# A change to a kernel

A Trainium2 kernel in raw Bass. Each change is traced through the code before it is run; then its result is given, and at the end why.

## The inputs

The reference program's inputs, by name, type and shape:

~~~text
x: float32 [16, 256, 512]
ctx_1024: float32 [16, 256, 512]
g_xattn: float32 [1]
g_ffn: float32 [1]
L0_xattn_Wq: float32 [512, 512]
L0_xattn_Wkv: float32 [512, 1024]
L0_ffn_gate_w: float32 [512, 8]
L0_ffn_gate_b: float32 [8]
L0_ffn_w1: float32 [8, 512, 512]
L0_ffn_b1: float32 [8, 512]
L0_ffn_w2: float32 [8, 512, 512]
L0_ffn_b2: float32 [8, 512]
L0_ffn_w3: float32 [8, 512, 512]
L0_ffn_b3: float32 [8, 512]
~~~

## The kernel

This version passes the check below. Parts that the changes do not touch are left out, as marked.

~~~python
from contextlib import ExitStack
import numpy as np
import concourse.bass as bass
from concourse import mybir
F32 = mybir.dt.float32
F32R = mybir.dt.float32r
I32 = mybir.dt.int32
U32 = mybir.dt.uint32
BF16 = mybir.dt.bfloat16
ALU = mybir.AluOpType
ACT = mybir.ActivationFunctionType
AX_X = mybir.AxisListType.X
P = 128
B, S, D, E = 16, 256, 512, 8
TOK = B * S
TOPK = 2
DC = D // P
RC = S // P
TILE = 352
CHUNKS = [(a, min(P, TILE - a)) for a in range(0, TILE, P)]
TH = len(CHUNKS)
EXPERTS_OWN = (TH * D + DC * D + 3 * DC * TILE) * 4 + 224
TILES_MAX = -(-TOK // TILE)
NT_MIN = -(-TOK * TOPK // TILE)
NT = (TOK * TOPK + E * (TILE - 1)) // TILE
REGION = TILES_MAX * TILE
NSLOT = E * REGION
GLO = 32
EPS = 1e-5
SCALE = 1.0 / float(np.sqrt(D))
def need(eng, sem, value):
    if not isinstance(value, int) or value > 0:
        eng.wait_ge(sem, value)
def exists(m, count):
    return not isinstance(m, int) or 0 <= m < count
# ... lines 36 to 47 left out
QB = 32
NQ = P // QB
BY_BLOCKS = 4
KNOWN = B - 4
EARLY = 8
# ... lines 53 to 61 left out
def flamingo_block(nc, x, x_t, ctx_t, g_xattn, g_ffn, wq_t, wk_t, wv, gate_w, gate_b,
# ... lines 63 to 67 left out
    rows_dram = nc.dram_tensor("rows_dram", (TILE, D), F32).ap()
# ... lines 69 to 71 left out
    with ExitStack() as ctx:
        def sem(name):
            return ctx.enter_context(nc.semaphore(name))
        def alloc(stack, name, shape, dt):
            return stack.enter_context(nc.sbuf_tensor(name, shape, dt))
        ident = alloc(ctx, "ident", [P, P], F32)
        tri = alloc(ctx, "tri", [P, P], F32)
        ident_half = alloc(ctx, "ident_half", [P, P], BF16)
        tri_half = alloc(ctx, "tri_half", [P, P], BF16)
        ones_half = alloc(ctx, "ones_half", [P, P], BF16)
        tg_attn = alloc(ctx, "tg_attn", [P, 1], F32)
        tg_ffn = alloc(ctx, "tg_ffn", [P, 1], F32)
        g_raw = alloc(ctx, "g_raw", [P, 2], F32)
        wq_mean = alloc(ctx, "wq_mean", [P, DC, 2], F32)
        iota_i = alloc(ctx, "iota_i", [P, E], I32)
# ... lines 87 to 92 stand in the diff
        tokall = alloc(ctx, "tokall", [P, B * RC], U32)
        base = alloc(ctx, "base", [P, RC, E], F32)
        table = alloc(ctx, "table", [P, NT, 2], I32)
        extra = alloc(ctx, "extra", [P, 1], I32)
        tile_onehot = alloc(ctx, "tile_onehot", [P, E, NT], F32)
        part = alloc(ctx, "part", [P, DC], F32)
        v_add = alloc(ctx, "v_add", [P, E, DC], F32)
        v_sum = alloc(ctx, "v_sum", [P, E, DC], F32)
        ind24 = alloc(ctx, "ind24", [3 * E, TOK], BF16)
        with ExitStack() as tmp:
            alloc(tmp, "x_head_room", [P, 2 * RC * D], F32)
            wq_raw = alloc(tmp, "wq_raw", [P, DC, D], F32)
            wk_raw = alloc(tmp, "wk_raw", [P, DC, D], F32)
# ... lines 106 to 108 left out
            wk_hi = alloc(tmp, "wk_hi", [P, DC, D], F32R)
            wk_lo = alloc(tmp, "wk_lo", [P, DC, D], F32R)
        x_all = alloc(ctx, "x_all", [P, B, RC, D], F32)
        with ExitStack() as ph:
# ... lines 113 to 136 left out
            gb = alloc(ph, "gb", [E, 1], F32)
# ... lines 138 to 145 left out
            nbias = alloc(ph, "nbias", [P, RC], F32)
            ssum = alloc(ph, "ssum", [P, RC], F32)
            rsum = alloc(ph, "rsum", [P, RC], F32)
# ... lines 149 to 162 stand in the diff
            prod = alloc(ph, "prod", [P, RC, TOPK, E], F32)
# ... lines 164 to 171 stand in the diff
            le = alloc(ph, "le", [P, NT, E - 1], F32)
            lep = alloc(ph, "lep", [P, NT, E - 1], F32)
# ... lines 174 to 181 stand in the diff
        with ExitStack() as ph:
            w_raw = [alloc(ph, f"w_raw{n}", [P, DC, D], F32) for n in range(2)]
            w_hi0 = alloc(ph, "w_hi0", [P, DC, D], F32R)
# ... lines 185 to 189 left out
            wb = alloc(ph, "wb", [P, TILE, 2], F32)
            et_hi = alloc(ph, "et_hi", [P, DC, TILE], F32R)
            et_lo = alloc(ph, "et_lo", [P, DC, TILE], F32R)
            alloc(ph, "xt_rest", [P, (3 * DC * S + RC * S - 2 * TILE - 2 * DC * TILE)], F32)
# ... lines 194 to 198 left out
            bias = [alloc(ph, f"bias{n}", [P, DC], F32) for n in range(3)]
# ... lines 200 to 214 left out
        bank = [ctx.enter_context(nc.psum_tensor(f"bank{n}", [P, 512], F32)) for n in range(8)]
# ... lines 216 to 233 left out
        R_LOGIT_LOW = bR[GLO:GLO + E, 0:S]
        R_IND = bR[0:3 * E, 0:S]
        R_PROB = bR[:, 256:256 + RC * E]
# ... lines 237 to 240 left out
        s_conv = sem("s_conv")
# ... lines 242 to 247 left out
        s_wk_in = [sem(f"s_wk_in{n}") for n in range(DC)]
        s_wv_in = sem("s_wv_in")
        s_wq_hi, s_wk_hi, s_wv_hi, s_gw_hi = sem("s_wq_hi"), sem("s_wk_hi"), sem("s_wv_hi"), sem("s_gw_hi")
# ... lines 251 to 262 left out
        v_done, v_his, v_los = sem("v_done"), sem("v_his"), sem("v_los")
        pv_done, coef_ready, x2_done, xn2_out = sem("pv_done"), sem("coef_ready"), sem("x2_done"), sem("xn2_out")
# ... lines 265 to 270 stand in the diff
        w_in = [sem(f"w_in{n}") for n in range(3)]
        b_in = [sem(f"b_in{n}") for n in range(3)]
# ... lines 273 to 277 left out
        l_done = [sem(f"l_done{n}") for n in range(3)]
        relu_done = [sem(f"relu_done{n}") for n in range(2)]
# ... lines 280 to 292 stand in the diff
        def sends_by_end(n):
            return sum(1 for m in range(B) if buf(m, m % 2) == n)
# ... lines 295 to 302 left out
        def tiles_in_use(eng):
            eng.wait_ge(table_step, NTAB)
# ... lines 305 to 311 left out
        def _(sp):
            for n in range(DC):
                sp.dma_start(wq_raw[:, n], wq_t[:, n]).then_inc(s_wq_in[n], 16)
                sp.dma_start(wk_raw[:, n], wk_t[:, n]).then_inc(s_wk_in[n], 16)
# ... lines 316 to 318 left out
            sp.dma_start(g_raw[:, 0:1], g_xattn.rearrange("(a n) -> a n", a=1).broadcast_to([P, 1])).then_inc(s_small, 16)
            sp.dma_start(g_raw[:, 1:2], g_ffn.rearrange("(a n) -> a n", a=1).broadcast_to([P, 1])).then_inc(s_small, 16)
            sp.dma_start(gw_raw[:], gate_w).then_inc(s_small, 16)
            sp.dma_start(gb[:], gate_b.rearrange("(e n) -> e n", n=1)).then_inc(s_small, 16)
# ... lines 323 to 331 left out
            def batch(b, parity):
                if exists(b + 1, B) and not (isinstance(b, int) and b + 1 == 0):
                    need(sp, c_los, b + 1)
                    sp.dma_start(c_raw[:], ctx_t[b + 1] if isinstance(b, int) else
                                 ctx_t[bass.ds(b + 1, 1)].rearrange("a p c s -> (a p) c s")).then_inc(c_in, 16)
# ... lines 337 to 345 left out
                if exists(b + 2, B) and not (isinstance(b, int) and b + 2 == 0):
                    need(sp, xt_los, b + 2)
                    sp.dma_start(xt_raw[:], x_t[b + 2] if isinstance(b, int) else
                                 x_t[bass.ds(b + 2, 1)].rearrange("a p c s -> (a p) c s")).then_inc(xt_in, 16)
            batch(-2, 0)
            pipeline(sp, batch, *BATCHES)
            def load_w(n, m):
# ... lines 353 to 355 left out
                def load():
# ... lines 357 to 359 left out
                    else:
                        for q in range(NQ):
                            rows = w_dram[0][bass.ds(e, 1), :, q].rearrange("a (i k) d -> i (a k) d", k=DC)
                            sp.dma_start(w_raw[0][q * QB:(q + 1) * QB], rows).then_inc(w_in[0], 16)
# ... lines 364 to 380 left out
            def load_idx(m):
# ... lines 382 to 384 left out
                for c, (first, rows) in enumerate(CHUNKS):
                    sp.dma_start(idx[0:rows, c], slot_pair[bass.ds(r + first, rows)]).then_inc(idx_in, 16)
# ... lines 387 to 393 left out
            sp.wait_ge(early_step, NEARLY)
            for n in range(2):
                sp.wait_ge(pair_sent[n], 16 * RC * TOPK * KNOWN // 2)
# ... lines 397 to 416 left out
            def store_rows(m):
# ... lines 418 to 423 left out
                sp.dma_start(rows_dram[full * P:], xg[0:TILE - full * P, full]).then_inc(rows_out, 16)
            def load_quarters(m):
# ... lines 426 to 429 left out
                for q in range(NQ):
                    rows = rows_dram[:, q * P:(q + 1) * P].rearrange("(g b) d -> b g d", b=QB)
                    sp.dma_start(xq[q * QB:(q + 1) * QB], rows).then_inc(xq_in, 16)
# ... lines 433 to 454 left out
            for n in range(NSEND):
                sp.wait_ge(pair_sent[n], 16 * RC * TOPK * sends_by_end(n))
# ... lines 457 to 463 left out
        def _(pool):
# ... lines 465 to 475 left out
            pool.iota(iota_i[:], pattern=[[1, E]], base=0, channel_multiplier=0).then_inc(s_iota, 1)
            pool.iota(ebase_i[:], pattern=[[REGION, E]], base=0, channel_multiplier=0).then_inc(s_iota, 1)
            pool.iota(jidx_i[:], pattern=[[1, NT]], base=0, channel_multiplier=0).then_inc(s_iota, 1)
            pool.iota(tokall[:].rearrange("p (b c) -> p b c", c=RC), pattern=[[S, B], [1, RC]], base=0, channel_multiplier=RC).then_inc(s_iota, 1)
            pool.wait_ge(s_pool_const, 5)
            def inverse_deviation(mv, rn, done, m):
                wait_alone(pool, "pool")
                pool.tensor_scalar(rn[:, 0, :], mv[:, :, 1], EPS, None, ALU.add).then_inc(done, 1)
# ... lines 484 to 487 left out
            def norm1_scale(m):
# ... lines 489 to 491 left out
                pool.tensor_scalar(rn1[:, 2, :], rn1[:, 1, :], SCALE, None, ALU.mult).then_inc(ln1_small, 1)
                pool.tensor_scalar(rn1[:, 3, :], rn1[:, 1, :], -SCALE, None, ALU.mult).then_inc(ln1_small, 1)
            def norm2_scale(m):
# ... lines 495 to 497 left out
                pool.tensor_scalar(rn2[:, 2, :], mv2[:, :, 0], -1.0, None, ALU.mult).then_inc(ln2_small, 1)
                pool.wait_ge(ln2_small, 4 * m + 3)
                pool.tensor_tensor(rn2[:, 3, :], rn2[:, 2, :], rn2[:, 1, :], ALU.mult).then_inc(ln2_small, 1)
            def context_low(m):
                need(pool, c_his, m + 1)
                pool.tensor_tensor(c_lo[:], c_raw[:], c_hi[:].bitcast(F32), ALU.subtract).then_inc(c_los, 1)
# ... lines 504 to 525 left out
            def gather(m):
# ... lines 527 to 534 left out
                rows = xn2_dram[0:KNOWN * S] if isinstance(m, int) and m < EARLY else xn2_dram
# ... lines 536 to 539 left out
            def h_low(n, m):
                if n == 1 and isinstance(m, int) and m == 0:
                    pool.wait_ge(gate_done, B)
                    pool.wait_ge(xn2_out, 16 * B)
                for k in range(2):
                    pool.wait_ge(h_his[n], 2 * m + k + 1)
                    pool.tensor_tensor(h_lo[n][:, 2 * k:2 * k + 2], h[:, 2 * k:2 * k + 2],
                                       h_hi[n][:, 2 * k:2 * k + 2].bitcast(F32), ALU.subtract).then_inc(h_los[n], 1)
            for n in range(DC):
                pool.wait_ge(s_wk_hi, n + 1)
# ... lines 550 to 570 left out
            for n in filter(by_pool, range(B * RC)):
                pool.wait_ge(res_copied, pool_rows(n + 1))
                row = x_all[:, n // RC, n % RC]
                pool.tensor_tensor(row, v_rows[:, (n // 4) % 2], row, ALU.add).then_inc(res_pool, 1)
        @block.scalar
        def _(act):
            def exp(m):
                need(act, nbias_ready, 2 * (m + 1))
                need(act, tp_done, m)
                for c in range(RC):
                    act.activation(pexp[:, c], bS[:, c * S:(c + 1) * S], ACT.Exp, bias=nbias[:, c:c + 1],
                                   scale=rn1[:, 2, c:c + 1], accum_out=ssum[:, c:c + 1]).then_inc(exp_done, 1)
            def xt_high(m):
                act.wait_ge(xt_in, 16 * (m + 1))
                need(act, qa_done, 2 * m)
                act.activation(by_row(xt_hi), by_token(xt_raw), ACT.Copy).then_inc(xt_his, 1)
            def v_high(m):
                need(act, pv_done, 2 * m)
                for k in range(RC):
                    need(act, v_done, 2 * m + k + 1)
                    act.activation(v_hi[:, k], bV[k][:], ACT.Copy).then_inc(v_his, 1)
            def context_high(m):
                need(act, c_in, 16 * (m + 1))
                need(act, v_done, 2 * m)
                act.activation(c_hi[:], c_raw[:], ACT.Copy).then_inc(c_his, 1)
            def pt_high(m):
                need(act, tp_done, m + 1)
                act.activation(pt_hi[:], bS[:].rearrange("p (c s) -> p c s", c=RC), ACT.Copy).then_inc(pt_his, 1)
            def gt_high(m):
                need(act, gate_done, m)
                for k in range(2):
                    need(act, tg_done, 2 * m + k + 1)
                    act.activation(gt_hi[:, 2 * k:2 * k + 2], gate_banks(m)[k][:].rearrange("p (c s) -> p c s", c=2),
                                   ACT.Copy).then_inc(gt_his, 1)
            def qa_high(m):
                need(act, sc_done, m)
                if isinstance(m, int) and m == 0:
                    for n in range(DC):
                        act.wait_ge(qa_done, n // 2 + 1)
                        copied = act.activation(qa_hi[:, n], first_qa[n][:, 0:S], ACT.Copy)
                        if n % 2 == 1:
                            copied.then_inc(qa_his, 1)
                    return
                for k in range(2):
# ... lines 615 to 623 stand in the diff
                need(act, tg_done, 2 * m)
                need(act, xn2_out, 16 * m)
                for c in range(RC):
                    act.activation(xn2[:, c], x_all[:, bass.ds(m, 1), c].rearrange("p a d -> p (a d)"),
                                   ACT.Identity, bias=rn2[:, 3, c:c + 1], scale=rn2[:, 1, c:c + 1]
                                   ).then_inc(xn2_ready, 1)
            def batch(b, parity):
                if exists(b, B):
                    exp(b)
                if exists(b - 1, B):
                    norm2(b - 1)
                if exists(b, B):
                    v_high(b)
                if exists(b + 1, B) and not (isinstance(b, int) and b == BATCHES[0]):
                    context_high(b + 1)
                if exists(b, B):
# ... lines 640 to 656 stand in the diff
                act.wait_ge(a_mm, n + 1)
                act.activation(a_hi[:, n], bA[n][:], ACT.Copy).then_inc(a_his, 1)
            act.wait_ge(s_wv_in, 16)
            act.activation(wv_hi[:], wv_raw[:], ACT.Copy).then_inc(s_wv_hi, 1)
# ... lines 661 to 664 left out
            act.activation(gw[:, :, 0:E], gw_raw[:], ACT.Copy).then_inc(s_gw_hi, 1)
            pipeline(act, batch, *BATCHES)
            def split_w(n, m):
                act.wait_ge(w_in[n], W_IN[n] * (m + 1))
                need(act, l_done[n], 2 * m)
                act.activation(w_hi[n][:], w_raw[n][:], ACT.Copy).then_inc(w_his[n], 1)
            def relu_half(n, m, k):
# ... lines 672 to 676 left out
                for oc in range(2 * k, 2 * k + 2):
                    act.activation(h[:, oc], layer_banks(n, m)[oc][:, 0:TILE], ACT.Relu,
                                   bias=bias[n][:, oc:oc + 1]).then_inc(relu_done[n], 1)
                need(act, l_done[n + 1], 2 * m)
                if n == 1 and isinstance(m, int) and m == 0:
                    act.wait_ge(gate_done, B)
                act.wait_ge(relu_done[n], DC * m + 2 * k + 2)
                act.activation(h_hi[n][:, 2 * k:2 * k + 2], h[:, 2 * k:2 * k + 2], ACT.Copy).then_inc(h_his[n], 1)
# ... lines 685 to 688 left out
            def et_high(m, chunks=range(TH)):
                need(act, l_done[0], 2 * m)
                if not isinstance(m, int):
                    act.wait_ge(et_ready, m - BY_BLOCKS + 1)
                    act.activation(et_hi[:], et[:], ACT.Copy).then_inc(et_his, TH)
                    return
                for c in chunks:
                    a, n = CHUNKS[c]
                    act.wait_ge(te_done, TH * m + c + 1)
                    act.activation(et_hi[:, :, a:a + n], row_banks(m)[c][:, 0:DC * n].rearrange("p (c s) -> p c s", c=DC),
                                   ACT.Copy).then_inc(et_his, 1)
            exp(B - 1)
            norm2(B - 2)
# ... lines 702 to 710 stand in the diff
            relu_half(0, 0, 0)
# ... lines 712 to 726 stand in the diff
                    relu(1, j)
                if has_tile(1, left):
# ... lines 729 to 736 left out
            act.activation(v24[:, D // 2:], bank[1][0:3 * E, 0:D // 2], ACT.Copy).then_inc(v24_ready, 1)
            for n in filter(by_pool, range(B * RC)):
                act.wait_ge(o_done, n + 1)
                need(act, res_pool, pool_rows(n) - 1)
                act.activation(v_rows[:, (n // 4) % 2], bank[n % 8][:], ACT.Copy).then_inc(res_copied, 1)
        @block.vector
        def _(dve):
# ... lines 744 to 747 left out
            dve.tensor_copy(iota_e[:], iota_i[:]).then_inc(s_conv, 1)
            dve.tensor_copy(ebase[:], ebase_i[:]).then_inc(s_conv, 1)
            dve.tensor_copy(jidx[:], jidx_i[:]).then_inc(s_conv, 1)
            dve.tensor_copy(base[:, 0], ebase_i[:]).then_inc(s_conv, 1)
            dve.tensor_scalar(thr[:], jidx_i[:, 0:TILES_MAX], float(TILE), None, ALU.mult).then_inc(s_conv, 1)
            dve.memset(gw[:].bitcast(F32), 0.0).then_inc(s_gw_zero, 1)
# ... lines 754 to 759 stand in the diff
                    dve.bn_stats(st[:, c], x_all[:, bass.ds(src_batch, 1), c].rearrange("p a d -> p (a d)")
                                 ).then_inc(bn_step, 1)
# ... lines 762 to 765 left out
            def low(dst, src, hi, done):
                dve.tensor_tensor(dst, src, hi.bitcast(F32), ALU.subtract).then_inc(done, 1)
            def two(bk):
                return bk[:].rearrange("p (c s) -> p c s", c=2)
            def exp_bias(m):
# ... lines 771 to 775 left out
                dve.tensor_tensor(nbias[:], smax[:], rn1[:, 3, :], ALU.mult).then_inc(nbias_ready, 1)
# ... lines 777 to 789 left out
            def gt_low(m):
                for k in range(2):
                    need(dve, gt_his, 2 * m + k + 1)
                    low(gt_lo[:, 2 * k:2 * k + 2], two(gate_banks(m)[k]), gt_hi[:, 2 * k:2 * k + 2], gt_los)
# ... lines 794 to 811 stand in the diff
                both = pair[:, k].rearrange("p (c k) a -> p c k a", c=RC)
                dve.tensor_copy(both[:, :, :, 0], tokall[:, bass.ds(m * RC, RC)].unsqueeze(2).broadcast_to([P, RC, TOPK])
                                ).then_inc(slot_step, 1)
                dve.tensor_copy(both[:, :, :, 1].bitcast(F32), top[:, :, 0:TOPK]).then_inc(slot_step, 1)
            def qa_low(m):
                if isinstance(m, int) and m == 0:
                    for n in range(DC):
                        dve.wait_ge(qa_his, n // 2 + 1)
                        rest = dve.tensor_tensor(qa_lo[:, n], first_qa[n][:, 0:S], qa_hi[:, n].bitcast(F32), ALU.subtract)
                        if n % 2 == 1:
                            rest.then_inc(qa_los, 1)
                    return
                for k in range(2):
# ... lines 825 to 841 stand in the diff
                dve.reciprocal(rsum[:], ssum[:]).then_inc(coef_ready, 1)
                dve.wait_ge(coef_ready, 2 * m + 1)
                dve.tensor_scalar(coef[:], rsum[:], tg_attn[:, 0:1], None, ALU.mult).then_inc(coef_ready, 1)
                dve.wait_ge(coef_ready, 2 * m + 2)
                for c in range(RC):
                    row = x_all[:, bass.ds(m, 1), c].rearrange("p a d -> p (a d)")
                    need(dve, pv_done, 2 * m + c + 1)
                    dve.scalar_tensor_tensor(out=row, in0=bV[c][:], scalar=coef[:, c:c + 1], in1=row,
                                             op0=ALU.mult, op1=ALU.add).then_inc(x2_done, 1)
                dve.wait_ge(x2_done, 2 * m + 2)
                need(dve, ln2_small, 4 * m)
# ... lines 853 to 875 stand in the diff
                if exists(b, B):
                    exp_bias(b)
                if isinstance(b, int) and b == KNOWN + 2:
                    early_table()
                if exists(b - 2, B):
                    two_best(b - 2)
                if exists(b + 1, B):
# ... lines 883 to 885 left out
                if exists(b, B):
# ... lines 887 to 895 left out
                if exists(b, B):
# ... lines 897 to 901 left out
            def tile_list(do, first, n, passed):
                do(dve.tensor_tensor_scan(cum[:], onesE[:], ntile[:], 0.0, ALU.mult, ALU.add))
                do(dve.tensor_tensor(le[:, 0:n], cum[:, 0:E - 1].unsqueeze(1).broadcast_to([P, n, E - 1]),
                                     jidx[:, 0:n].unsqueeze(2).broadcast_to([P, n, E - 1]), ALU.is_le))
                do(dve.tensor_reduce(tile_e[:, first:first + n], le[:, 0:n], AX_X, ALU.add))
# ... lines 907 to 934 stand in the diff
                step = [0]
                def do(ins):
                    link(ins, table_step, step)
                do(dve.tensor_reduce(before[:], tile_onehot[:, :, 0:EARLY], AX_X, ALU.add))
                count_tiles(do, ntile_all[:], 1)
# ... lines 940 to 946 stand in the diff
                if first_norm:
                    seconds = m - 1 if not isinstance(m, int) else max(0, m - 1)
# ... lines 949 to 951 left out
            def wq_minus_mean(n):
                dve.wait_ge(s_wq_in[n], 16)
                dve.tensor_reduce(wq_mean[:, n, 0:1], wq_raw[:, n], AX_X, ALU.add).then_inc(s_wq_sum, 1)
                dve.wait_ge(s_wq_sum, n + 1)
                dve.tensor_scalar(wq_mean[:, n, 1:2], wq_mean[:, n, 0:1], -1.0 / D, None, ALU.mult).then_inc(s_wq_mean, 1)
# ... lines 957 to 980 left out
            def et_low(m, chunks=range(TH)):
                if not isinstance(m, int):
                    dve.wait_ge(et_his, TH * (m + 1))
                    dve.tensor_tensor(et_lo[:], et[:], et_hi[:].bitcast(F32), ALU.subtract).then_inc(et_los, TH)
                    return
                for c in chunks:
                    a, n = CHUNKS[c]
                    dve.wait_ge(et_his, TH * m + c + 1)
                    low(et_lo[:, :, a:a + n], row_banks(m)[c][:, 0:DC * n].rearrange("p (c s) -> p c s", c=DC),
                        et_hi[:, :, a:a + n], et_los)
# ... lines 991 to 994 left out
            def weights_of(m):
                dve.wait_ge(b_in[2], 16 * (m + 1))
                dve.wait_ge(wb_in, 16 * (m + 1))
                dve.tensor_scalar(nb3[:], bias[2][:], -1.0, None, ALU.mult).then_inc(wsum_step, 1)
                dve.tensor_reduce(wsum[:], wb[:, :, 1], AX_X, ALU.add).then_inc(wsum_step, 1)
            def weighted_sum(m, last=False):
                dve.wait_ge(wsum_step, 2 * m + 2)
                for oc in range(DC):
# ... lines 1003 to 1007 left out
                    dve.scalar_tensor_tensor(out=z, in0=z, scalar=nb3[:, oc:oc + 1], in1=wb[:, :, 1],
                                             op0=ALU.max, op1=ALU.mult,
                                             accum_out=acc[:, oc:oc + 1]).then_inc(tail_small, 1)
                    dve.wait_ge(tail_small, DC * m + oc + 1)
                need(dve, v_acc, 2 * m)
                dve.scalar_tensor_tensor(out=part[:], in0=bias[2][:], scalar=wsum[:, 0:1], in1=acc[:],
                                         op0=ALU.mult, op1=ALU.add).then_inc(part_done, 1)
# ... lines 1015 to 1019 left out
                dve.tensor_tensor(v_sum[:], v_sum[:], v_add[:], ALU.add).then_inc(v_acc, 1)
# ... lines 1021 to 1043 left out
            et_low(2)
            slots(B - 1, (B - 1) % 2)
            weights_of(0)
            weighted_sum(0)
# ... lines 1048 to 1055 stand in the diff
                if has_tile(0, left):
                    w_low(2, j)
                    h_rest(1, j)
# ... lines 1059 to 1073 left out
            dve.tensor_scalar(v3[:, :, 0], v_all, tg_ffn[:, 0:1], None, ALU.mult).then_inc(v_step, 1)
            dve.wait_ge(v_step, 2)
            dve.scalar_tensor_tensor(out=vs_rest[:], in0=v_all, scalar=tg_ffn[:, 0:1], in1=v3[:, :, 0],
                                     op0=ALU.mult, op1=ALU.subtract).then_inc(v_step, 1)
# ... lines 1078 to 1080 left out
            dve.tensor_tensor(v3[:, :, 2], vs_rest[:], v3[:, :, 1], ALU.subtract).then_inc(v_step, 1)
            dve.wait_ge(vt_done, 1)
            dve.tensor_copy(v24[:, 0:D // 2], bank[0][0:3 * E, 0:D // 2]).then_inc(v24_ready, 1)
            for n in range(B * RC):
                if not by_pool(n):
                    dve.wait_ge(o_done, n + 1)
                    row = x_all[:, n // RC, n % RC]
                    dve.tensor_tensor(row, bank[n % 8][:], row, ALU.add).then_inc(res_dve, 1)
        @block.tensor
        def _(pe):
# ... lines 1091 to 1113 left out
            for c in range(DC):
                pe.wait_ge(s_wq_hi, c + 1)
                pe.wait_ge(s_wk_hi, c + 1)
# ... lines 1117 to 1120 left out
                for n in range(DC):
                    rows = slice(n * P, (n + 1) * P)
# ... lines 1123 to 1151 left out
            def ranks(m):
# ... lines 1153 to 1159 left out
                last.then_inc(rank_done, 1)
# ... lines 1161 to 1173 left out
            def x_times_a(m):
                need(pe, xt_los, m + 1)
                if isinstance(m, int) and m == 0:
                    for c in range(DC):
                        pe.wait_ge(a_los, c + 1)
                        for n in range(DC):
                            rows = slice(n * P, (n + 1) * P)
                            out = first_qa[n][:, 0:S]
                            pe.matmul(out, a_hi[:, c, rows], xt_hi[:, c], start=(c == 0), stop=False)
                            pe.matmul(out, a_hi[:, c, rows], xt_lo[:, c], start=False, stop=False)
                            last = pe.matmul(out, a_lo[:, c, rows], xt_hi[:, c], start=False, stop=(c == DC - 1))
# ... lines 1185 to 1188 left out
                for n in range(DC):
                    split_product(bQ[n // 2][:, (n % 2) * S:(n % 2 + 1) * S], cols(a_hi, a_lo, n * P, P),
                                  cols(xt_hi, xt_lo, 0, S), qa_done if n % 2 == 1 else None)
            def gate_logits(m):
# ... lines 1193 to 1199 stand in the diff
                for i in range(1, DC):
                    last = pe.matmul(bR[0:GLO + E, 0:S], gw[:, i], gt_hi[:, i], start=False, stop=(i == DC - 1))
                last.then_inc(gate_done, 1)
# ... lines 1203 to 1257 left out
            def layer2_first():
                need(pe, w_los[1], 1)
                for k in range(2):
                    need(pe, h_los[0], k + 1)
                    for oc in range(2):
                        z = layer_banks(1, 0)[oc][:, 0:TILE]
                        rows = slice(oc * P, (oc + 1) * P)
                        for i in range(2 * k, 2 * k + 2):
                            pe.matmul(z, w_hi[1][:, i, rows], h_hi[0][:, i], start=(i == 0), stop=False)
                            pe.matmul(z, w_hi[1][:, i, rows], h_lo[0][:, i], start=False, stop=False)
                            last = pe.matmul(z, w_lo[1][:, i, rows], h_hi[0][:, i], start=False, stop=(i == DC - 1))
                last.then_inc(l_done[1], 1)
            def layer2_half(m, k, left=AHEAD + 1):
# ... lines 1271 to 1274 left out
                        need(pe, et_los, TH * (m + 2))
                    need(pe, relu_done[1], DC * m)
# ... lines 1277 to 1283 stand in the diff
                need(pe, h_los[1], 2 * (m + 1))
                need(pe, relu_done[0], DC * (m + 1) + (3 if k == 0 and isinstance(m, int) and m == 0 else 2 + 2 * k))
                layer_half(2, m, k)
            def layer3_by_parts(m):
                need(pe, w_los[2], m + 1)
                need(pe, part_done, m)
                for k in range(2):
                    need(pe, h_los[1], 2 * m + k + 1)
                    for oc in range(DC):
                        z = layer_banks(2, m)[oc][:, 0:TILE]
                        rows = slice(oc * P, (oc + 1) * P)
# ... lines 1295 to 1377 left out
def kernel(x, ctx_1024, g_xattn, g_ffn, L0_xattn_Wq, L0_xattn_Wkv, L0_ffn_gate_w, L0_ffn_gate_b,
# ... lines 1379 to 1403 left out
    xn2_dram = nc.dram_tensor("xn2_dram", (TOK, D), F32).ap()
# ... lines 1405 to 1409 left out
~~~

## The check

Each version is built for the chip and then run in the instruction-level simulator with its race detector on. The run must end, and the outputs must be finite and agree with the reference within bounds. A version can fail by a data race, a semaphore race, a deadlock, NaN or inf, wrong values, a read of memory that it has not written, or a refusal by the build. The simulator fills memory that was never written with NaN and refuses most reads of bytes that still belong to an earlier tile. The race detector takes semaphore waits and drains, with what follows from them, as order. Queue order serves between TensorE's matmuls and transposes, except in the row-tile case below; on another engine it does not order a compute instruction's write after an earlier compute instruction's read, whatever the distance. It also counts as data races, when nothing orders them, two engines on one PSUM bank and 32-partition quadrant, reads included; two matmuls from different row tiles of one tiling mode into one bank and quadrant; and two Pool instructions in which different Q7 cores both read or both write the same 16 partitions, the cores being counted from each operand's start partition. A wait on an engine's compute instruction covers its earlier compute instructions. Most reads of SBUF or PSUM bytes last written under another tensor's name are refused, padding included.

## Change 1, to the kernel above

~~~diff
--- before.py
+++ after.py
@@ -87,6 +87,8 @@
         ebase_i = alloc(ctx, "ebase_i", [P, E], I32)
         jidx_i = alloc(ctx, "jidx_i", [P, NT], I32)
         thr = alloc(ctx, "thr", [P, TILES_MAX], F32)
+        thr_e = alloc(ctx, "thr_e", [P, 2, E, TILES_MAX], F32)
+        first_row = alloc(ctx, "first_row", [P, NT], F32)
         iota_e = alloc(ctx, "iota_e", [P, E], F32)
         ebase = alloc(ctx, "ebase", [P, E], F32)
         jidx = alloc(ctx, "jidx", [P, NT], F32)
@@ -149,14 +151,12 @@
             coef = alloc(ph, "coef", [P, RC], F32)
             logit_low = alloc(ph, "logit_low", [E, S], F32)
             logit = alloc(ph, "logit", [E, S], F32)
-            gmax = alloc(ph, "gmax", [E, 2], F32)
+            gmax = alloc(ph, "gmax", [E, 1], F32)
             gexp = alloc(ph, "gexp", [E, S], F32)
             gsum = alloc(ph, "gsum", [E, 2], F32)
             probs = alloc(ph, "probs", [E, S], F32)
-            pr = alloc(ph, "pr", [P, RC, E], F32)
             top = alloc(ph, "top", [P, RC, E], F32)
             topi = alloc(ph, "topi", [P, RC, E], U32)
-            topf = alloc(ph, "topf", [P, RC, TOPK], F32)
             oh = alloc(ph, "oh", [P, RC, TOPK, E], F32)
             ind3 = alloc(ph, "ind3", [P, RC, 3, E], BF16)
             full = alloc(ph, "full", [P, RC, E], F32)
@@ -164,8 +164,6 @@
             pos = alloc(ph, "pos", [P, RC, TOPK], F32)
             slot_u = alloc(ph, "slot_u", [P, NSEND, RC * TOPK], U32)
             pair = alloc(ph, "pair", [P, NSEND, RC * TOPK, 2], U32)
-            cnt = alloc(ph, "cnt", [P, E], F32)
-            cnt_low = alloc(ph, "cnt_low", [P, E], F32)
             ntile = alloc(ph, "ntile", [P, E], F32)
             cum = alloc(ph, "cum", [P, E], F32)
             onesE = alloc(ph, "onesE", [P, E], F32)
@@ -174,8 +172,7 @@
             tile_e = alloc(ph, "tile_e", [P, NT], F32)
             tile_prev = alloc(ph, "tile_prev", [P, NT], F32)
             row1 = alloc(ph, "row1", [P, NT], F32)
-            row2 = alloc(ph, "row2", [P, NT], F32)
-            row3 = alloc(ph, "row3", [P, NT], F32)
+            row2 = alloc(ph, "row2", [P, 1], F32)
             before = alloc(ph, "before", [P, E], F32)
             ntile_all = alloc(ph, "ntile_all", [P, E], F32)
             passed = alloc(ph, "passed", [P, E - 1], F32)
@@ -265,6 +262,7 @@
         tg_done, gt_his, gt_los = sem("tg_done"), sem("gt_his"), sem("gt_los")
         gate_done, gmax_ready, gexp_done, probs_ready = sem("gate_done"), sem("gmax_ready"), sem("gexp_done"), sem("probs_ready")
         pt8_done, top_step, rank_done, slot_step = sem("pt8_done"), sem("top_step"), sem("rank_done"), sem("slot_step")
+        ind24_done = sem("ind24_done")
         pair_sent = [sem(f"pair_sent{n}") for n in range(NSEND)]
         v_acc = sem("v_acc")
         early_step, table_step = sem("early_step"), sem("table_step")
@@ -280,13 +278,14 @@
         h_his = [sem(f"h_his{n}") for n in range(2)]
         h_los = [sem(f"h_los{n}") for n in range(2)]
         bn_step, gate_step = sem("bn_step"), sem("gate_step")
+        gate_low_done = sem("gate_low_done")
         tail_small, wsum_step, part_done = sem("tail_small"), sem("wsum_step"), sem("part_done")
         v_step, vt_done, v24_ready = sem("v_step"), sem("vt_done"), sem("v24_ready")
         last_done = sem("last_done")
         o_done, out_sent = sem("o_done"), sem("out_sent")
         res_dve, res_copied, res_pool = sem("res_dve"), sem("res_copied"), sem("res_pool")
-        NTOP, NSTEP = 8, 9
-        NEARLY, NTAB = 15, 20
+        NTOP, NSTEP = 6, 8
+        NEARLY, NTAB = 11, 17
         waited = {name: sem(f"waited_{name}") for name in ("sp", "act", "pool", "dve", "pe")}
         def buf(m, parity):
             return m - KNOWN + 1 if isinstance(m, int) and m > KNOWN else parity
@@ -615,9 +614,15 @@
                     need(act, qa_done, 2 * m + k + 1)
                     act.activation(qa_hi[:, 2 * k:2 * k + 2], bQ[k][:].rearrange("p (c s) -> p c s", c=2),
                                    ACT.Copy).then_inc(qa_his, 1)
+            def indicators(m):
+                act.wait_ge(rank_done, m + 1)
+                act.activation(ind24[:, bass.ds(m * S, S)], R_IND, ACT.Copy).then_inc(ind24_done, 1)
+            def gate_low(m):
+                act.wait_ge(gate_done, m + 1)
+                act.activation(logit_low[:], R_LOGIT_LOW, ACT.Identity, bias=gb[:, 0:1]).then_inc(gate_low_done, 1)
             def gate_exp(m):
-                need(act, gmax_ready, 2 * (m + 1))
-                act.activation(gexp[:], logit[:], ACT.Exp, bias=gmax[:, 1:2], accum_out=gsum[:, 0:1]
+                need(act, gmax_ready, m + 1)
+                act.activation(gexp[:], logit[:], ACT.Exp, bias=gmax[:, 0:1], accum_out=gsum[:, 0:1]
                                ).then_inc(gexp_done, 1)
             def norm2(m):
                 need(act, ln2_small, 4 * (m + 1))
@@ -640,17 +645,20 @@
                     pt_high(b)
                 if exists(b - 1, B):
                     gt_high(b - 1)
+                if exists(b - 2, B):
+                    indicators(b - 2)
                 if exists(b + 1, B):
                     qa_high(b + 1)
                 if exists(b - 1, B):
+                    gate_low(b - 1)
                     gate_exp(b - 1)
                 if exists(b + 2, B):
                     xt_high(b + 2)
             for n in range(DC):
+                act.wait_ge(s_wk_in[n], 16)
+                act.activation(wk_hi[:, n], wk_raw[:, n], ACT.Copy).then_inc(s_wk_hi, 1)
                 act.wait_ge(s_wq_mean, n + 1)
                 act.activation(wq_hi[:, n], wq_raw[:, n], ACT.Identity, bias=wq_mean[:, n, 1:2]).then_inc(s_wq_hi, 1)
-                act.wait_ge(s_wk_in[n], 16)
-                act.activation(wk_hi[:, n], wk_raw[:, n], ACT.Copy).then_inc(s_wk_hi, 1)
             xt_high(0)
             context_high(0)
             for n in range(DC):
@@ -702,9 +710,11 @@
             v_high(B - 1)
             pt_high(B - 1)
             gt_high(B - 2)
+            indicators(B - 3)
             et_high(0, range(2))
             split_w(0, 0)
             et_high(0, range(2, TH))
+            gate_low(B - 2)
             gate_exp(B - 2)
             split_w(1, 0)
             act.wait_ge(b_in[0], 16)
@@ -712,15 +722,18 @@
             relu_half(0, 0, 1)
             norm2(B - 1)
             et_high(1)
+            indicators(B - 2)
             split_w(0, 1)
             gt_high(B - 1)
             split_w(2, 0)
             relu(1, 0)
             split_w(1, 1)
+            gate_low(B - 1)
             gate_exp(B - 1)
             relu(0, 1)
             split_w(0, 2)
             et_high(2)
+            indicators(B - 1)
             def tile(j, left):
                 if has_tile(0, left):
                     split_w(2, j)
@@ -754,6 +767,12 @@
             dve.memset(v_sum[:], 0.0).then_inc(v_step, 1)
             dve.wait_ge(v_step, 1)
             dve.wait_ge(s_conv, 5)
+            for n, less in enumerate((TILE, 1)):
+                dve.scalar_tensor_tensor(out=thr_e[:, n], in0=thr[:].unsqueeze(1).broadcast_to([P, E, TILES_MAX]),
+                                         scalar=float(less), in1=ebase[:].unsqueeze(2).broadcast_to([P, E, TILES_MAX]),
+                                         op0=ALU.add, op1=ALU.add).then_inc(s_conv, 1)
+            dve.tensor_scalar(first_row[:], jidx[:], float(TILE), None, ALU.mult).then_inc(s_conv, 1)
+            dve.wait_ge(s_conv, 8)
             def stats(src_batch, st, mv, done, step_sem_base):
                 wait_alone(dve, "dve")
                 for c in range(RC):
@@ -794,18 +813,17 @@
             def slots(m, parity):
                 k = buf(m, parity)
                 dve.wait_ge(rank_done, m + 1)
-                dve.tensor_copy(ind24[:, bass.ds(m * S, S)], R_IND).then_inc(slot_step, 1)
                 dve.tensor_tensor(base[:, 1], base[:, 0], R_TOT[:, 0:E], ALU.add).then_inc(slot_step, 1)
-                dve.wait_ge(slot_step, NSTEP * m + 2)
+                dve.wait_ge(slot_step, NSTEP * m + 1)
                 dve.tensor_tensor(full[:].rearrange("p c e -> p (c e)"), R_RANK,
                                   base[:].rearrange("p c e -> p (c e)"), ALU.add).then_inc(slot_step, 1)
-                dve.wait_ge(slot_step, NSTEP * m + 3)
+                dve.wait_ge(slot_step, NSTEP * m + 2)
                 dve.tensor_tensor(base[:, 0], base[:, 1], R_TOT[:, E:2 * E], ALU.add).then_inc(slot_step, 1)
                 dve.tensor_tensor(prod[:], oh[:], full[:].unsqueeze(2).broadcast_to([P, RC, TOPK, E]), ALU.mult
                                   ).then_inc(slot_step, 1)
+                dve.wait_ge(slot_step, NSTEP * m + 4)
+                dve.tensor_reduce(pos[:], prod[:], AX_X, ALU.add).then_inc(slot_step, 1)
                 dve.wait_ge(slot_step, NSTEP * m + 5)
-                dve.tensor_reduce(pos[:], prod[:], AX_X, ALU.add).then_inc(slot_step, 1)
-                dve.wait_ge(slot_step, NSTEP * m + 6)
                 if k < 2:
                     need(dve, pair_sent[k], 16 * RC * TOPK // 2 * (m - parity))
                 dve.tensor_copy(slot_u[:, k], pos[:].rearrange("p c k -> p (c k)")).then_inc(slot_step, 1)
@@ -825,17 +843,13 @@
                     need(dve, qa_his, 2 * m + k + 1)
                     low(qa_lo[:, 2 * k:2 * k + 2], two(bQ[k]), qa_hi[:, 2 * k:2 * k + 2], qa_los)
             def gate_softmax(m):
-                need(dve, gate_done, m + 1)
-                dve.tensor_scalar(logit_low[:], R_LOGIT_LOW, gb[:, 0:1], None, ALU.add).then_inc(gate_step, 1)
-                dve.wait_ge(gate_step, 3 * m + 1)
+                dve.wait_ge(gate_low_done, m + 1)
                 dve.tensor_tensor(logit[:], R_LOGIT, logit_low[:], ALU.add).then_inc(gate_step, 1)
-                dve.wait_ge(gate_step, 3 * m + 2)
-                dve.tensor_reduce(gmax[:, 0:1], logit[:], AX_X, ALU.max).then_inc(gmax_ready, 1)
-                dve.wait_ge(gmax_ready, 2 * m + 1)
-                dve.tensor_scalar(gmax[:, 1:2], gmax[:, 0:1], -1.0, None, ALU.mult).then_inc(gmax_ready, 1)
+                dve.wait_ge(gate_step, 2 * m + 1)
+                dve.tensor_reduce(gmax[:], logit[:], AX_X, ALU.max, negate=True).then_inc(gmax_ready, 1)
                 dve.wait_ge(gexp_done, m + 1)
                 dve.reciprocal(gsum[:, 1:2], gsum[:, 0:1]).then_inc(gate_step, 1)
-                dve.wait_ge(gate_step, 3 * m + 3)
+                dve.wait_ge(gate_step, 2 * m + 2)
                 dve.tensor_scalar(probs[:], gexp[:], gsum[:, 1:2], None, ALU.mult).then_inc(probs_ready, 1)
             def attended(m):
                 need(dve, exp_done, RC * (m + 1))
@@ -853,23 +867,19 @@
                 stats(m, st2, mv2, ln2_stat, bn_before(m, False))
             def two_best(m):
                 need(dve, pt8_done, m + 1)
-                dve.tensor_copy(pr[:].rearrange("p c e -> p (c e)"), R_PROB).then_inc(top_step, 1)
-                dve.wait_ge(top_step, NTOP * m + 1)
                 wait_alone(dve, "dve")
                 for c in range(RC):
-                    dve.max(top[:, c], pr[:, c]).then_inc(top_step, 1)
-                dve.wait_ge(top_step, NTOP * m + 3)
+                    dve.max(top[:, c], R_PROB[:, c * E:(c + 1) * E]).then_inc(top_step, 1)
+                dve.wait_ge(top_step, NTOP * m + 2)
                 wait_alone(dve, "dve")
                 for c in range(RC):
-                    dve.max_index(topi[:, c], top[:, c], pr[:, c]).then_inc(top_step, 1)
+                    dve.max_index(topi[:, c], top[:, c], R_PROB[:, c * E:(c + 1) * E]).then_inc(top_step, 1)
+                dve.wait_ge(top_step, NTOP * m + 4)
+                dve.tensor_tensor(oh[:],
+                                  topi[:, :, 0:TOPK].unsqueeze(3).broadcast_to([P, RC, TOPK, E]),
+                                  iota_e[:].unsqueeze(1).unsqueeze(1).broadcast_to([P, RC, TOPK, E]), ALU.is_equal
+                                  ).then_inc(top_step, 1)
                 dve.wait_ge(top_step, NTOP * m + 5)
-                dve.tensor_copy(topf[:], topi[:, :, 0:TOPK]).then_inc(top_step, 1)
-                dve.wait_ge(top_step, NTOP * m + 6)
-                dve.tensor_tensor(oh[:].rearrange("p c k e -> p (c k) e"),
-                                  topf[:].rearrange("p c k -> p (c k)").unsqueeze(2).broadcast_to([P, RC * TOPK, E]),
-                                  iota_e[:].unsqueeze(1).broadcast_to([P, RC * TOPK, E]), ALU.is_equal
-                                  ).then_inc(top_step, 1)
-                dve.wait_ge(top_step, NTOP * m + 7)
                 dve.tensor_tensor(ind3[:], oh[:, :, 0].unsqueeze(2).broadcast_to([P, RC, 3, E]),
                                   oh[:, :, 1].unsqueeze(2).broadcast_to([P, RC, 3, E]), ALU.add).then_inc(top_step, 1)
             def batch(b, parity):
@@ -907,28 +917,25 @@
                 do(dve.tensor_tensor(lep[:, 0:n], le[:, 0:n],
                                      passed.unsqueeze(1).broadcast_to([P, n, E - 1]), ALU.mult))
                 do(dve.tensor_reduce(tile_prev[:, 0:n], lep[:, 0:n], AX_X, ALU.add))
-                do(dve.tensor_tensor(row1[:, 0:n], jidx[:, 0:n], tile_prev[:, 0:n], ALU.subtract))
-            def count_tiles(do, out, less):
+                do(dve.scalar_tensor_tensor(out=row1[:, 0:n], in0=tile_prev[:, 0:n], scalar=-float(TILE),
+                                            in1=first_row[:, 0:n], op0=ALU.mult, op1=ALU.add))
+            def count_tiles(do, out, begun):
                 passed_k = le[:].rearrange("p n e -> p (n e)")[:, 0:E * TILES_MAX].rearrange("p (e k) -> p e k", e=E)
-                do(dve.tensor_tensor(cnt[:], base[:, 0], ebase[:], ALU.subtract))
-                do(dve.tensor_scalar(cnt_low[:], cnt[:], float(less), None, ALU.subtract))
-                do(dve.tensor_tensor(passed_k, thr[:].unsqueeze(1).broadcast_to([P, E, TILES_MAX]),
-                                     cnt_low[:].unsqueeze(2).broadcast_to([P, E, TILES_MAX]), ALU.is_le))
+                do(dve.tensor_tensor(passed_k, thr_e[:, begun],
+                                     base[:, 0].unsqueeze(2).broadcast_to([P, E, TILES_MAX]), ALU.is_le))
                 do(dve.tensor_reduce(out, passed_k, AX_X, ALU.add))
             def write_table(do, first, n):
                 rows = slice(first, first + n)
-                do(dve.tensor_scalar(row2[:, 0:n], row1[:, 0:n], float(TILE), None, ALU.mult))
-                do(dve.scalar_tensor_tensor(out=row3[:, 0:n], in0=tile_e[:, rows], scalar=float(REGION),
-                                            in1=row2[:, 0:n], op0=ALU.mult, op1=ALU.add))
+                do(dve.scalar_tensor_tensor(out=table[:, rows, 1], in0=tile_e[:, rows], scalar=float(REGION),
+                                            in1=row1[:, 0:n], op0=ALU.mult, op1=ALU.add))
                 do(dve.tensor_copy(table[:, rows, 0], tile_e[:, rows]))
-                do(dve.tensor_copy(table[:, rows, 1], row3[:, 0:n]))
                 do(dve.tensor_tensor(tile_onehot[:, :, rows], tile_e[:, rows].unsqueeze(1).broadcast_to([P, E, n]),
                                      iota_e[:].unsqueeze(2).broadcast_to([P, E, n]), ALU.is_equal))
             def early_table():
                 step = [0]
                 def do(ins):
                     link(ins, early_step, step)
-                count_tiles(do, ntile[:], TILE)
+                count_tiles(do, ntile[:], 0)
                 tile_list(do, 0, EARLY, ntile[:, 0:E - 1])
                 write_table(do, 0, EARLY)
             def full_table():
@@ -940,7 +947,8 @@
                 do(dve.tensor_tensor(ntile[:], ntile_all[:], before[:], ALU.subtract))
                 do(dve.tensor_tensor(passed[:], ntile_all[:, 0:E - 1], before[:, 1:E], ALU.subtract))
                 tile_list(do, EARLY, NT - EARLY, passed[:])
-                do(dve.tensor_scalar(row1[:, 0:NT - EARLY], row1[:, 0:NT - EARLY], before[:, 0:1], None, ALU.add))
+                do(dve.tensor_scalar(row2[:], before[:, 0:1], float(TILE), None, ALU.mult))
+                do(dve.tensor_scalar(row1[:, 0:NT - EARLY], row1[:, 0:NT - EARLY], row2[:, 0:1], None, ALU.add))
                 do(dve.tensor_scalar(extra[:], cum[:, E - 1:E], float(NT_MIN - EARLY), None, ALU.subtract))
                 write_table(do, EARLY, NT - EARLY)
             def bn_before(m, first_norm):
@@ -1048,8 +1056,8 @@
             w_low(2, 1)
             full_table()
             w_low(1, 2)
+            et_low(3)
             w_low(0, 3)
-            et_low(3)
             weights_of(1)
             weighted_sum(1)
             def tile(j, left):
@@ -1193,7 +1201,8 @@
                 if isinstance(m, int) and m == 0:
                     pe.wait_ge(s_gw_lo, 1)
                 need(pe, gt_los, 2 * (m + 1))
-                need(pe, slot_step, NSTEP * (m - 1) + 4)
+                need(pe, slot_step, NSTEP * (m - 1) + 3)
+                need(pe, ind24_done, m)
                 pe.matmul(bR[0:GLO + E, 0:S], gw[:, 0], gt_hi[:, 0], start=True, stop=False)
                 for i in range(DC):
                     pe.matmul(R_LOGIT, gw[:, i, 0:E], gt_lo[:, i], start=False, stop=False)
@@ -1277,7 +1286,8 @@
                 if isinstance(m, int) and m == 1:
                     need(pe, relu_done[0], 2 * DC)
                     if k == 1:
-                        need(pe, slot_step, NSTEP * (B - 1) + 4)
+                        need(pe, slot_step, NSTEP * (B - 1) + 3)
+                        need(pe, ind24_done, B)
                 layer_half(1, m, k)
             def layer3_half(m, k):
                 need(pe, w_los[2], m + 1)
~~~

### Trace

1. Hunks in order.
- Allocations: `thr_e` [P,2,E,TILES_MAX], `first_row` [P,NT] added; `pr`, `topf`, `cnt`, `cnt_low`, `row3` removed; `gmax` to one column, `row2` to [P,1].
- Semaphores: `ind24_done`, `gate_low_done` added; NTOP 8 to 6, NSTEP 9 to 8, NEARLY 15 to 11, NTAB 20 to 17.
- ScalarE: new `indicators` (reads R_IND, writes `ind24`) and `gate_low` (reads R_LOGIT_LOW, writes `logit_low`); `gate_exp` wait changed; calls placed in `batch` and in the tail; the wk copy moves before the wq copy.
- VectorE: setup of `thr_e`, `first_row`; `slots` loses the `ind24` copy; `gate_softmax`, `two_best`, `tile_list`, `count_tiles`, `write_table`, `full_table` rewritten; `et_low(3)` moves before `w_low(0, 3)`.
- TensorE: `gate_logits` and `layer2_half` wait on slot_step +3 and on `ind24_done`.

2. Step counts. `slots` increments: base1, full, base0, prod, pos, slot_u, two pair copies: 8 = NSTEP. Its waits +1, +2, +4, +5 each cover the producer they need (base1; full; prod; pos). `two_best`: two max, two max_index, `oh`, `ind3`: 6 = NTOP. `early_table`: 2 in count_tiles, 6 in tile_list, 3 in write_table: 11 = NEARLY. `full_table`: 1 + 2 + 2 + 6 + 3 + 3 = 17 = NTAB. s_conv: 5 + 2 + 1 = 8, and the wait is for 8. All agree.

3. Values. Old test: thr <= (base - ebase) - less. New: thr + less + ebase <= base, with index 0 holding TILE and index 1 holding 1; early uses 0. The full call passes 1, as before, now an index to less = 1. Row: old (j - prev) * TILE; new prev * -TILE + first_row, equal. The later offset is now `before[:, 0:1]` times TILE, put through `row2`, so units match. `negate=True` on the max reduction replaces the multiply by -1. The values are small integers, exact in fp32. The int32 output of `table[:, rows, 1]` comes straight from the arithmetic, as `extra` already does.

4. Operands. `dve.max` reads PSUM and `max_index` takes `top` from SBUF plus R_PROB from PSUM. The Trainium skill's PSUM page allows one VectorE tensor input from PSUM, and says the index pair is judged apart; each has one here. `oh` reads U32 `topi` with F32 `iota_e`: inputs are converted. `indicators` writes bf16 into SBUF, not PSUM, so the narrow-write rule does not arise.

5. `gate_low` hazards. ScalarE writes `logit_low` for m after gate_done m+1. Could VectorE still be reading it for m-1? ScalarE's own `gate_exp(m-1)` came earlier and waits `gmax_ready, m`, which follows that read. Could it meet VectorE in bR? R_LOGIT_LOW is partitions 32:40, quadrant 1. `gate_logits(m)` waits `slot_step, NSTEP * (m - 1) + 3`, so the reads of slots(m-1) precede gate_done, and VectorE waits `gate_low_done, m + 1` before reading R_LOGIT. Closed. The wait for `gb` on ScalarE lies in left-out lines.

6. `gmax` and R_PROB reuse. `gmax` for m is written after VectorE waited gexp_done for m-1, so the one column is free. R_PROB is read by max_index until top_step 4; `ind3` is later on the same queue behind waits +4 and +5, and `ranks` consumes ind3. The wait in `ranks` itself is left out.

7. `indicators` against `slots`: does anything keep ScalarE's read of R_IND apart from VectorE's reads of R_TOT and R_RANK? R_IND is `bR[0:3 * E, 0:S]`, quadrant 0 of bR. The definitions of R_TOT and R_RANK are left out. Yet `gate_logits` writes only bR, and before the change it waited for slot_step +4, the base0 step, past ind24, base1 and full; `layer2_half` does likewise. These waits make sense if R_TOT and R_RANK are in bR, and both are read over all 128 partitions, so over quadrant 0. The removed copy had been a VectorE instruction, so the three reads were by one engine and could not collide.

8. Now take a middle batch, b = 8. ScalarE runs indicators(6) before qa_high(9). If VectorE's slots(6) stands after qa_low(9), its wait on qa_his covers indicators(6), as a wait covers earlier instructions of that engine. The place of slots in VectorE's batch is left out, so the middle trips remain undecided.

9. The last trip is printed. ScalarE: `et_high(2)`, then `indicators(B - 1)`. VectorE: `et_low(2)`, then `slots(B - 1, (B - 1) % 2)`. With m = 15, `indicators` waits only `rank_done, 16`; `slots` waits only `rank_done, 16`. VectorE's last wait on ScalarE before that is et_his 2*3+3 = 9, which is et_high(2)'s last chunk, one instruction before indicators(15). Thus VectorE is not held for indicators(15). In the other direction, ScalarE waits on no slot_step between. After et_his 9 ScalarE may read bR[0:24, 0:256] while VectorE, once the et_low subtractions issue, reads R_TOT.

10. Could an unseen line order it? `ind24_done` is a new name and no line outside the diff can wait on it; the diff's own waits are on TensorE, in `gate_logits` and `layer2_half`. The printed lines between et_low(2) and the slots call hold no other wait. The Trainium skill's PSUM page states that two engines on one bank and quadrant collide even when both read and at disjoint columns, and the check counts it. The suspicion stands. A further case is the tail `indicators(B - 2)` after et_high(1); its VectorE partner is in left-out lines.

11. Remaining places. `layer2_half` waits both counters before reusing bR, so TensorE against these reads is ordered. `ind24` is written once per batch by ScalarE and the `ind24_done, B` wait at layer2 precedes later TensorE use of it. Swapping wk and wq copies needs only independent loads. `et_low(3)` before `w_low(0, 3)` needs ScalarE's et_high(3), whose place in `tile` is left out; no cycle is visible.

12. Forecast. Arithmetic, counts and operands agree. The one open fault is the unordered pair of reads of bR quadrant 0, ScalarE `indicators(15)` and VectorE `slots(15)`, absent a wait in `slots`. It rests on R_TOT or R_RANK lying in bR, which the TensorE waits indicate. It would be reported as a PSUM bank race; a hang through `et_low(3)` ranks far behind.

Verdict before the run: it fails with a data race (chance of passing: 17 in 100).

### Result

The version failed with a data race.

~~~text
PsumBankConflict: PSUM bank conflict (core 0): DVE READ(bank7) and the earlier Activation READ(bank7) both use PSUM bank 7, partitions 0-31, and nothing orders them: the earlier instruction is Activation instruction #58 and engine DVE is only synchronized with Activation instructions through #57.
Prior Instruction I-2420 : ACT Activation wait:S[rank_done]>=1 out=[dt.bfloat16@ind24_set:[[4096, 24], [1, 256]]] in=[dt.float32@bank7_set:[[512, 24], [1, 256]], 0, 1, 0] func=ActivationFunctionType.Copy  update:S[ind24_done]++1
Current Instruction I-3385 : DVE TensorTensor wait:S[rank_done]>=1 out=[dt.float32@base_set+8:[[16, 128], [1, 8]]] in=[dt.float32@base_set:[[16, 128], [1, 8]], dt.float32@bank7_set+304:[[512, 128], [1, 8]]] op=AluOpType.add  update:S[slot_step]++1
~~~

## Trying a fix

Step 9 found this pair at trip 15; `rank_done` >= 1 puts the message at trip 0. Activation #58 is `indicators(0)`; DVE's `base[:, 1]` addition, synchronized through #57, reads bank 7 too. `slots` must wait for `ind24_done`, which covers all its bank reads.

~~~diff
--- before.py
+++ after.py
@@ -814,4 +814,5 @@
                 k = buf(m, parity)
                 dve.wait_ge(rank_done, m + 1)
+                dve.wait_ge(ind24_done, m + 1)
                 dve.tensor_tensor(base[:, 1], base[:, 0], R_TOT[:, 0:E], ALU.add).then_inc(slot_step, 1)
                 dve.wait_ge(slot_step, NSTEP * m + 1)
~~~

The wait puts each ScalarE read of `R_IND` before the VectorE reads of that trip; no count or space changes. The new risk is a cycle. At trip 0 VectorE has already waited through #57, and #58 itself waits only for `rank_done`; trip 15 is alike after `et_high(2)`. The left-out place of `slots(B - 2)` likely follows `et_low(1)`, which would be safe. That place and a fault hidden in later trips keep some doubt. Chance of passing: 85 in 100.

The patched version passed the check.

The run confirms that the wait on `ind24_done` removes the reported conflict and that no wait cycle shows in the simulator; the patched version was not run on a chip. It is a cure: `slots` serves every trip, so each pair of reads is ordered. The older wait on `rank_done` is now implied. VectorE gives up starting `slots` before ScalarE's copy ends. The forecast's place for `slots(B - 2)` was a guess at left-out lines.

## Why change 1 failed

The deciding rule stands in the check and on the Trainium skill's PSUM page: two engines on one bank and quadrant must be ordered, even when both only read. Before the change one engine, VectorE, made all these reads.

Results on a chip would be at risk when the reads overlap: the page measured a ScalarE read with a VectorE read raising `PSUM_COLLISION`, with wrong data mostly returned.

The trace in hindsight. Step 9 found the missing order, though at m = 15. Step 7 inferred from the TensorE waits that `R_TOT` lies in `bR`; the message supports this, both reads being on one bank.

Step 12 is false in "The one open fault is the unordered pair ... `indicators(15)` and VectorE `slots(15)`": the reported pair belongs to m = 0, in a batch trip, and of those trips step 8 took only b = 8 and left the middle ones undecided. The place of `slots` there is in left-out lines. Whether the pair at 15 would also be reported was not run. The counts 11, 17, 8 and 6 recount correctly.

The patched version keeps `et_low(3)` before `w_low(0, 3)`, so the hang doubted in steps 11 and 12 does not occur in the simulator.

To carry over. When one of several PSUM reads is moved to another engine, check that the new reader and the remaining readers of that bank and quadrant are ordered against one another, not only after the matmul that filled it, and check the first and the middle trips as well as the last.
